# A change to a kernel

A Trainium2 kernel in raw Bass. Each change is traced through the code before it is run; then its result is given, and at the end why.

## The inputs

From the reference program:

~~~python
kernel_name = 'mk_seq_preln_d1_jaxref_r8_cb554c'
_drawn_inputs = setup_inputs
def setup_inputs(seed: int=0):
    np.random.seed(seed)
    _w = jnp.asarray
    def _L0_attn_setup():
        import jax, jax.numpy as jnp
        import numpy as np
        D_MODEL = 256
        N_HEADS = 16
        N_KV = 4
        GROUP = N_HEADS // N_KV
        D_K = D_MODEL // N_HEADS
        D_V = D_MODEL // N_KV
        THETA = 10000.0
        Q_DIM = N_HEADS * D_K
        K_DIM = N_KV * D_K
        V_DIM = N_KV * D_V
        def _apply_rope(t, sin, cos):
            half = t.shape[-1] // 2
            x1, x2 = (t[..., :half], t[..., half:])
            rot = jnp.concatenate([-x2, x1], axis=-1)
            return t * cos + rot * sin
        key = jax.random.key(seed)
        k1, k2, k3 = jax.random.split(key, 3)
        x = jax.random.normal(k1, (2, 256, D_MODEL), dtype=jnp.float32)
        W_attn = jax.random.normal(k2, (D_MODEL, Q_DIM + K_DIM + V_DIM), dtype=jnp.float32) * 0.02
        W_out = jax.random.normal(k3, (N_HEADS * D_V, D_MODEL), dtype=jnp.float32) * 0.02
        b_out = jnp.zeros((D_MODEL,), dtype=jnp.float32)
        return {'x': x, 'W_attn': W_attn, 'W_out': W_out, 'b_out': b_out}
    _L0_attn_in = _L0_attn_setup()
    def _L0_ffn_setup():
        import jax, jax.numpy as jnp
        import numpy as np
        B, S, D, E, R, TOP_K = (4, 512, 256, 6, 16, 2)
        key = jax.random.key(seed)
        ks = jax.random.split(key, 9)
        scale = 0.02
        return {'x': jax.random.normal(ks[0], (B, S, D), dtype=jnp.float32), 'W_base': jax.random.normal(ks[1], (D, D), dtype=jnp.float32) * scale, 'b_base': jax.random.normal(ks[2], (D,), dtype=jnp.float32) * scale, 'A_s': jax.random.normal(ks[3], (D, R), dtype=jnp.float32) * scale, 'B_s': jax.random.normal(ks[4], (R, D), dtype=jnp.float32) * scale, 'A_r': jax.random.normal(ks[5], (E, D, R), dtype=jnp.float32) * scale, 'B_r': jax.random.normal(ks[6], (E, R, D), dtype=jnp.float32) * scale, 'W_router': jax.random.normal(ks[7], (D, E), dtype=jnp.float32) * scale, 'b_router': jax.random.normal(ks[8], (E,), dtype=jnp.float32) * scale}
    _L0_ffn_in = _L0_ffn_setup()
    _d = {'L0_attn_x': _L0_attn_in['x'], 'L0_attn_W_attn': _L0_attn_in['W_attn'], 'L0_attn_W_out': _L0_attn_in['W_out'], 'L0_attn_b_out': _L0_attn_in['b_out'], 'L0_ffn_W_base': _L0_ffn_in['W_base'], 'L0_ffn_b_base': _L0_ffn_in['b_base'], 'L0_ffn_A_s': _L0_ffn_in['A_s'], 'L0_ffn_B_s': _L0_ffn_in['B_s'], 'L0_ffn_A_r': _L0_ffn_in['A_r'], 'L0_ffn_B_r': _L0_ffn_in['B_r'], 'L0_ffn_W_router': _L0_ffn_in['W_router'], 'L0_ffn_b_router': _L0_ffn_in['b_router']}
    _x0 = _d['L0_attn_x']
    _d['L0_attn_x'] = jax.random.normal(jax.random.fold_in(jax.random.key(seed), 1), (4, 1024, 256), dtype=_x0.dtype)
    del _x0
    return _d
def setup_inputs(seed=0):
    import zlib
    import numpy as np
    out = dict(_drawn_inputs(seed))
    spreads = {'L0_attn_b_out': (0.0, 0.718)}
    factors = {'L0_attn_W_attn': 8.0,
     'L0_attn_W_out': 8.0,
     'L0_ffn_b_base': 23.416,
     'L0_ffn_A_r': 7.5,
     'L0_ffn_B_r': 7.496,
     'L0_ffn_W_router': 8.0,
     'L0_ffn_b_router': 36.079,
     'L0_ffn_A_s': 8.0,
     'L0_ffn_B_s': 8.0}
    for name, (base, spread) in spreads.items():
        noise = np.random.default_rng([zlib.crc32(name.encode()), seed]).standard_normal(out[name].shape)
        drawn = base * np.exp(spread * noise) if base else spread * noise
        out[name] = jnp.asarray(drawn.astype(out[name].dtype))
    for name, factor in factors.items():
        out[name] = (out[name] * factor).astype(out[name].dtype)
    return out
~~~

## The kernel

This version passes the check below. Parts that the changes do not touch are left out, as marked.

~~~python
from contextlib import ExitStack, contextmanager
import concourse.bass as bass
from concourse import mybir
F32 = mybir.dt.float32
BF16 = mybir.dt.bfloat16
ALU = mybir.AluOpType
ACT = mybir.ActivationFunctionType
AX = mybir.AxisListType
P = 128
B, L, D = 4, 1024, 256
HEADS, KV = 16, 4
HPG = HEADS // KV
DK, DV = D // HEADS, D // KV
QK = HEADS * DK + KV * DK
QKV = QK + KV * DV
DC = D // P
TILES = B * L // P
TPB = L // P
HALF = TPB // 2
HT = HALF * P
GROUPS = B * KV
EPS = 1e-5
SCALE = DK ** -0.5
RUNS = ((0, 3, 0, 0), (3, 2, 1, 0), (5, 1, 2, 0))
SLOTS = 6
PARTS = 3
PC = -(-PARTS * QK // P)
PC_ROWS = PARTS * QK - (PC - 1) * P
KS = SLOTS * DK
NSH = 3
E, R, TOP_K = 6, 16, 2
NLR = R + E * R
# ... lines 33 to 38 left out
FSET = 2
SETS = TILES // FSET
FREE = 2
# ... lines 42 to 46 left out
def layer_kernel(nc, x, w_attn, w_out, b_out, w_base, b_base, a_s, b_s, a_r, b_r,
# ... lines 48 to 50 left out
    with ExitStack() as ctx:
        def sb(name, shape, dt=F32):
            return ctx.enter_context(nc.sbuf_tensor(name, shape, dt))
        def sem(name):
            return ctx.enter_context(nc.semaphore(name))
        qk_dram = nc.dram_tensor("qk_parts", [B, PARTS * QK, L], BF16).ap()
        v_dram = nc.dram_tensor("v_rows", [B, KV, P, TPB * DV], F32).ap()
        xs = sb("xs", [P, TILES, D])
        wa = sb("wa", [P, DC, QKV])
        wf = sb("wf", [P, DC, NF])
        wlr = sb("wlr", [NLR + 1, D])
        bo_row = sb("bo_row", [P, D])
        br_row = sb("br_row", [P, E])
        rope_sb = sb("rope_sb", [P, TPB, 2, DK])
        id32 = sb("id32", [P, P])
        id16 = sb("id16", [P, P], BF16)
        before_sb = sb("before_sb", [P, E * E])
        stats = sb("stats", [P, 4, 6])
        moments = sb("moments", [P, 4, 2])
        var_eps = sb("var_eps", [P, 4])
        rstd = sb("rstd", [P, 4])
        neg_half = sb("neg_half", [P, 2])
        xhat = sb("xhat", [P, 4, D])
        xhat_t = sb("xhat_t", [P, 4, DC, P])
        qk = sb("qk", [P, 2, QK])
        rope_c = sb("rope_c", [P, 2, QK])
        rope_s = sb("rope_s", [P, 2, QK])
        qkr = sb("qkr", [P, QK])
        rest = sb("rest", [P, QK])
        parts = sb("parts", [P, 2, PARTS * QK], BF16)
        parts_t = sb("parts_t", [P, 2, PC, HT], BF16)
        v_out = sb("v_out", [P, 2, KV, HALF * DV])
        q3 = [sb(f"q3_{e}", [P, HPG, L], BF16) for e in range(2)]
        k3 = [sb(f"k3_{e}", [P, L], BF16) for e in range(2)]
# ... lines 85 to 108 left out
        apart = sem("apart")
        ps = ctx.enter_context(nc.psum_tensor("ps", [P, 8, 512], F32))
        first_in = sem("first_in")
        weights_in = sem("weights_in")
        x_in = [sem(f"x_in{e}") for e in range(2)]
        consts = sem("consts")
        a_scaled = sem("a_scaled")
        a_norm = sem("a_norm")
        a_var = sem("a_var")
        a_rstd = sem("a_rstd")
        a_xhat = sem("a_xhat")
        a_xt = sem("a_xt")
# ... lines 121 to 123 left out
        a_v = sem("a_v")
        a_rope = sem("a_rope")
        a_roped = sem("a_roped")
        a_part0 = sem("a_part0")
        a_rest = sem("a_rest")
        a_part1 = sem("a_part1")
        a_split = sem("a_split")
        a_partt = sem("a_partt")
        a_kept = sem("a_kept")
# ... lines 133 to 140 stand in the diff
            for u in range(-lead, 0):
                step(0, u)
            with rounds(nc, eng, B - 1, 1) as b:
                for u in range(TPB):
                    step(b, u)
            for u in range(TPB):
# ... lines 147 to 152 stand in the diff
            by_part = qk_dram[b].rearrange("(k r) t -> k r t", k=PARTS)
            for slot, n, qp, kp in RUNS:
                rows = slice(slot * DK, (slot + n) * DK)
                q_rows = by_part[qp:qp + 1, bass.ts(g, DK * HPG), :].rearrange("k (d h) t -> k d (h t)", h=HPG)
                k_rows = by_part[kp:kp + n, HEADS * DK:QK, :].rearrange("k (d h) t -> k d h t", h=KV)[:, :, g, :]
                sp.dma_start(q3[e][rows, :, :].rearrange("r h t -> r (h t)"),
                             q_rows.to_broadcast([n, DK, HPG * L])).then_inc(done, 16)
                sp.dma_start(k3[e][rows, :], k_rows).then_inc(done, 16)
            sp.dma_start(vg[e][:, :, :].rearrange("p k e -> p (k e)"), v_dram[b, g, :, :]).then_inc(done, 16)
        def fetch_wo(sp, i, e):
            sp.dma_start(wo[e][:, :, :],
                         w_out[bass.ts(i % KV, HPG * DV), :].rearrange("(q p) n -> p q n", p=P)
                         ).then_inc(wo_loaded[e], 16)
        with nc.Block() as block:
            @block.sync
            def _(sp):
# ... lines 169 to 196 stand in the diff
                    half_row(b, 1)
                for par in range(2):
                    sp.wait_ge(a_stored[par], 1 + 16 * nstores)
                for i in range(2):
# ... lines 201 to 212 stand in the diff
                    xv, cv, sv = (a[:, p, :].rearrange("p (h i) -> p h i", i=DK) for a in (qk, rope_c, rope_s))
                    def table(k, lo, hi):
                        return rope_sb[:, u:u + 1, k, lo:hi].to_broadcast([P, nh, hi - lo])
                    pool.wait_ge(a_qk, FREE + t + 1)
                    pool.wait_ge(a_roped, FREE + t - 1)
                    nc.gpsimd.tensor_tensor(cv, xv, table(0, 0, DK), ALU.mult).then_inc(a_rope, 1)
                    nc.gpsimd.tensor_tensor(sv[:, :, 0:half], xv[:, :, half:DK], table(1, 0, half),
                                            ALU.mult).then_inc(a_rope, 1)
                    nc.gpsimd.tensor_tensor(sv[:, :, half:DK], xv[:, :, 0:half], table(1, half, DK),
# ... lines 222 to 232 stand in the diff
                        nc.gpsimd.tensor_tensor(rstd[:, slot], var_eps[:, slot], neg_half[:, 0:1],
                                                ALU.pow).then_inc(a_rstd, 1)
# ... lines 235 to 299 stand in the diff
                    rows = slice(c * P, (c + 1) * P)
                    load(wf[:, c, 0:D], w_base[rows, :], weights_in)
                    load(wf[:, c, D + R:D + NLR].rearrange("p (e r) -> p e r", r=R),
                         a_r[:, rows, :].rearrange("e p r -> p e r"), weights_in)
                load(wf[:, :, D:D + R], a_s.rearrange("(c p) r -> p c r", p=P), weights_in)
                load(wf[:, :, D + NLR:NF], w_router.rearrange("(c p) e -> p c e", p=P), weights_in)
# ... lines 306 to 311 stand in the diff
                act.sem_inc(a_kept, 2 * FREE)
                for e in range(2):
                    act.sem_inc(a_stored[e], 1)
                def step(b, u):
                    t = TPB * b + u
                    p = u % 2
                    if exists(t):
                        par, cols = u // HALF, slice(u % HALF * P, (u % HALF + 1) * P)
                        act.wait_ge(a_partt, FREE + t + 1)
                        if u % HALF == 0:
                            act.wait_ge(a_stored[par], 1 + 16 * nstores * b)
                        bank = ps[:, bank_pt + p, :].bitcast(BF16).rearrange("p (c n) -> p c n", n=P)
                        nc.scalar.copy(parts_t[:, par, 0:PC - 1, cols], bank[:, 0:PC - 1, :]).then_inc(a_kept, 1)
                        nc.scalar.copy(parts_t[0:PC_ROWS, par, PC - 1, cols],
                                       bank[0:PC_ROWS, PC - 1, :]).then_inc(a_kept, 1)
                    if exists(t + 4):
                        act.wait_ge(a_xt, FREE + t + 5)
                        act.wait_ge(a_proj, FREE + t + 3)
                        nc.scalar.copy(xhat_t[:, p].rearrange("p c n -> p (c n)"),
                                       ps[:, bank_xt + p, 0:D]).then_inc(a_xts, 1)
                    if exists(t + 3):
                        row, v = b + (u + 3) // TPB, (u + 3) % TPB
                        vpar, vu = v // HALF, v % HALF
                        act.wait_ge(a_proj, FREE + t + 4)
                        act.wait_ge(a_rope, 3 * FREE + 3 * (t + 2))
                        nc.scalar.copy(qk[:, 1 - p, :], ps[:, bank_qk + 1 - p, 0:QK]).then_inc(a_qk, 1)
                        if vu == 0:
                            act.wait_ge(a_stored[vpar], 1 + 16 * nstores * row)
                        nc.scalar.copy(v_out[:, vpar].rearrange("p g (n e) -> p g n e", e=DV)[:, :, vu, :],
                                       ps[:, bank_v + 1 - p, 0:D].rearrange("p (g e) -> p g e", e=DV)
                                       ).then_inc(a_v, 1)
                pipelined(act, step, 4)
                act.wait_ge(weights_in, 16 * nweights)
            @block.tensor
            def _(pe):
# ... lines 347 to 354 stand in the diff
                    if exists(t):
                        pe.wait_ge(a_split, t + 1)
                        pe.wait_ge(a_kept, 2 * FREE + 2 * (t - 1))
                        bank = ps[:, bank_pt + p, :].bitcast(BF16)
                        for c in range(PC):
                            n = min(P, PARTS * QK - c * P)
                            mm = nc.tensor.transpose(bank[0:n, c * P:(c + 1) * P],
                                                     parts[:, p, c * P:c * P + n], id16[:, :])
                        mm.then_inc(a_partt, 1)
                    if exists(t + 4):
                        pe.wait_ge(a_xhat, t + 5)
                        pe.wait_ge(a_xts, FREE + t + 3)
                        for c in range(DC):
                            mm = nc.tensor.transpose(ps[:, bank_xt + p, c * P:(c + 1) * P],
                                                     xhat[:, p, c * P:(c + 1) * P], id32[:, :])
                        mm.then_inc(a_xt, 1)
                    if exists(t + 3):
                        pe.wait_ge(a_xts, FREE + t + 4)
                        pe.wait_ge(a_qk, FREE + t + 2)
                        pe.wait_ge(a_v, FREE + t + 2)
                        for bank, lo, hi in ((bank_qk, 0, QK), (bank_v, QK, QKV)):
                            for c in range(DC):
                                mm = nc.tensor.matmul(ps[:, bank + 1 - p, 0:hi - lo], xhat_t[:, 1 - p, c, :],
                                                      wa[:, c, lo:hi], start=(c == 0), stop=(c == DC - 1))
                        mm.then_inc(a_proj, 1)
# ... lines 380 to 382 left out
        b_exp1 = sem("b_exp1")
        b_ln = sem("b_ln")
        b_chain = sem("b_chain")
        b_parts = sem("b_parts")
        b_misc = sem("b_misc")
        b_read = sem("b_read")
        b_rows = sem("b_rows")
        b_shift = sem("b_shift")
        b_s2 = sem("b_s2")
        b_exp2 = sem("b_exp2")
        b_pv = sem("b_pv")
        b_ctx = sem("b_ctx")
        bank_s1, bank_s2, bank_ctx, bank_misc = 0, 4, 6, 7
        nchain = 4
        with nc.Block() as block:
            def body(eng, step):
# ... lines 399 to 407 left out
            def used(i, what):
                gone = isinstance(i, int) and (i >= GROUPS or i == GROUPS - 1 and what == (2, 1))
                return NMISC * i - 1 + uses.index(what) - (1 if gone else 0)
            def projected(step, i, e, s):
                for half, k, after in ((0, 0, 1), (0, 1, 2), (1, 0, 5), (1, 1, 7)):
                    if (s - after) % TPB == 0:
                        blk = (s - after) // TPB - 1
                        if blk >= 0:
                            step(i, e, blk, half, k, used(i, (blk, half)))
                        elif not (isinstance(i, int) and i == 0):
                            step(i - 1, 1 - e, blk + 4, half, k, used(i, (blk, half)))
            def last(i):
# ... lines 420 to 422 left out
            def tile_at(i, e, n):
                if last(i) and n >= STEPS:
                    return None
                return (e + n // STEPS) % 2, n % STEPS // TPB, n % TPB
            @block.sync
            def _(sp):
                def put_shift(i, e, pair):
                    sp.wait_ge(b_rows, 2 * i + pair + 1)
                    sp.sem_inc(apart, 1)
                    for h in range(2):
                        sp.dma_start(q3[e][KS:KS + NSH, 2 * pair + h, :],
                                     shift_rows[pair][h * NSH:(h + 1) * NSH, :]).then_inc(b_shift, 16)
                def group(i, e, first=False):
                    if not first and not last(i):
                        sp.wait_ge(b_misc, NMISC * i + 1)
                        sp.sem_inc(apart, 1)
                    if not last(i):
                        fetch_wo(sp, i + 1, 1 - e)
                    put_shift(i, e, 1)
                    if not last(i):
                        put_shift(i + 1, 1 - e, 0)
                    if not isinstance(i, int) or i + 2 < GROUPS:
# ... lines 445 to 450 stand in the diff
                group(0, 0, first=True)
                with rounds(nc, sp, GROUPS - 3, 2, start=1) as i1:
                    for e in (1, 0):
                        group(i1 + (1 - e), e)
# ... lines 455 to 457 left out
            def _(pe):
                pe.sem_inc(b_pv, RING)
                def scores_max(j, e, h, qt, slots=2):
# ... lines 461 to 463 left out
                    for k in range(2):
                        mm = nc.tensor.matmul(ps[:, pair_bank + k, :], q3[e][0:KS, h, qt * P:(qt + 1) * P],
                                              k3[e][0:KS, k * HT:(k + 1) * HT], start=True, stop=True)
                    mm.then_inc(b_s1, 1)
                def shift_rows_t(unit, use, pair):
                    pe.wait_ge(b_parts, unit + 1)
                    pe.wait_ge(b_read, use)
                    rows = ps[0:2 * NSH, bank_misc, :].bitcast(BF16)
                    for qt in range(TPB):
                        mm = nc.tensor.transpose(rows[:, qt * P:(qt + 1) * P],
                                                 shift_parts[:, qt].rearrange("p h k -> p (h k)"), id16[:, :])
                    mm.then_inc(b_misc, 1)
                def scores(i, e, s):
# ... lines 477 to 480 left out
                    for h in range(2):
                        mm = nc.tensor.matmul(ps[:, bank_s2 + h, :], k3[e][0:KS + NSH, kt * P:(kt + 1) * P],
                                              q3[e][0:KS + NSH, 2 * pair + h, qh * HT:(qh + 1) * HT],
                                              start=True, stop=True)
                    mm.then_inc(b_s2, 1)
                def context(i, e, s):
                    kt = s % TPB
                    pe.wait_ge(b_exp2, STEPS * i + s + 1)
                    if kt == 0:
                        pe.wait_ge(b_ctx, 1 + 4 * i + s // TPB)
                    for h in range(2):
                        mm = nc.tensor.matmul(ps[h * DV:(h + 1) * DV, bank_ctx, :], vg[e][:, kt, :],
                                              probs[:, s % RING, h, :], start=(kt == 0), stop=(kt == TPB - 1))
                    mm.then_inc(b_pv, 1)
                def project(i, e, blk, half, k, use):
                    if k == 0:
                        pe.wait_ge(b_read, use)
# ... lines 498 to 502 left out
                    mm = nc.tensor.matmul(ps[:, bank_misc, k * D:(k + 1) * D],
                                          ctx_t[:, pair, qt * P:(qt + 1) * P],
                                          wo[e][:, pair, :], start=True, stop=True)
                    if k == 1:
                        mm.then_inc(b_misc, 1)
# ... lines 508 to 533 left out
            def _(act):
                act.sem_inc(b_exp1, FREE)
# ... lines 536 to 566 left out
            def _(dve):
                dve.sem_inc(b_ctx, 1)
# ... lines 569 to 574 left out
                def split_shift(unit, pair):
# ... lines 576 to 579 left out
                    nc.vector.tensor_tensor(shift[:, :], negm[:, pair, :], lnden[:, pair, :],
                                            ALU.subtract).then_inc(b_chain, 1)
# ... lines 582 to 584 left out
                    nc.vector.tensor_tensor(by_head[1], by_head[0], out_part[0], ALU.subtract).then_inc(b_chain, 1)
# ... lines 586 to 588 left out
                    nc.vector.tensor_tensor(out_part[2], by_head[1], out_part[1], ALU.subtract).then_inc(b_parts, 1)
                def copy_rows(unit, use, pair):
                    dve.wait_ge(b_misc, use + 1)
                    nc.vector.tensor_copy(shift_rows[pair][:, :],
                                          ps[0:2 * NSH, bank_misc, :].bitcast(BF16)).then_inc(b_read, 1)
                    dve.wait_ge(b_read, use + 1)
                    dve.sem_inc(b_rows, 1)
                def keep_context(i, s):
                    pair, qh = s // 16, s // TPB % 2
                    dve.wait_ge(b_pv, RING + STEPS * i + s + 1)
                    nc.vector.tensor_copy(ctx_t[:, pair, qh * HT:(qh + 1) * HT],
                                          ps[:, bank_ctx, :]).then_inc(b_ctx, 1)
                def add_output(i, e, blk, half, k, use):
                    if k == 0:
                        return
                    dve.wait_ge(b_misc, use + 1)
# ... lines 605 to 610 stand in the diff
                        copy_rows(2 * i + 1, used(i, "shift"), 1)
                    if s == 29 and not last(i):
# ... lines 613 to 618 stand in the diff
                        split_shift(2 * i + 2, 0)
                    if s > 0:
                        projected(add_output, i, e, s - 1)
                    elif not (isinstance(i, int) and i == 0):
                        projected(add_output, i - 1, 1 - e, STEPS - 1)
                    if s % TPB == TPB - 1:
                        keep_context(i, s)
                for j in range(LEAD):
                    row_max(j, 0, j // TPB, j % TPB, slots=3 if j < LEAD - 3 else 2)
# ... lines 628 to 633 left out
                for s in range(TPB):
# ... lines 635 to 649 left out
        c_out = sem("c_out")
        c_y = sem("c_y")
        c_stored = [sem(f"c_stored{q}") for q in range(2)]
        bank_ff, bank_cxt, bank_ht = 0, 4, 6
        ngate = 10
        with nc.Block() as block:
# ... lines 656 to 663 left out
            def real(k):
                return not isinstance(k, int) or 0 <= k < SETS
            @block.sync
            def _(sp):
                for q in range(2):
                    sp.sem_inc(c_stored[q], 1)
# ... lines 670 to 676 stand in the diff
                    sp.wait_ge(c_stored[q], 1 + 16 * SETS // 2)
            @block.gpsimd
            def _(pool):
                def step(k, q):
                    if real(k + 4):
                        slots = slice(FSET * q, FSET * (q + 1))
                        pool.wait_ge(c_var, k + 5)
                        nc.gpsimd.tensor_tensor(rstd[:, slots], var_eps[:, slots], neg_half[:, :],
                                                ALU.pow).then_inc(c_rstd, 1)
# ... lines 686 to 692 stand in the diff
                def aggregate(k, q, u):
                    slot = FSET * q + u
                    dve.wait_ge(c_norm, 2 * FSET * k + FSET + u)
                    dve.sem_inc(apart, 1)
                    nc.vector.bn_aggr(moments[:, slot, :], stats[:, slot, :]).then_inc(c_norm, 1)
                def variance(k, q):
                    slots = slice(FSET * q, FSET * (q + 1))
                    dve.wait_ge(c_norm, 2 * FSET * (k + 1))
                    nc.vector.tensor_scalar(var_eps[:, slots], moments[:, slots, 1], EPS, None,
                                            ALU.add).then_inc(c_var, 1)
                def norm(k, q, u):
                    slot = FSET * q + u
                    if u == 0:
                        dve.wait_ge(c_rstd, k + 1)
# ... lines 707 to 718 stand in the diff
                    wide, pairs = [P, FSET, E], [P, FSET, E, E]
                    done = ngate * k
                    if real(k):
                        dve.wait_ge(c_ff, FREE + k + 1)
                        nc.vector.tensor_tensor(lg[:, q], ff[:, :, D + NLR:NF],
                                                br_row[:, :].unsqueeze(1).to_broadcast(wide),
                                                ALU.add).then_inc(c_gate, 1)
                    if real(k + 4):
                        statistics(k + 4, q, 0)
                    if real(k):
                        dve.wait_ge(c_gate, done + 1)
                        nc.vector.tensor_reduce(lmax[:, q], lg[:, q], AX.X, ALU.max).then_inc(c_gate, 1)
                    if real(k + 4):
                        statistics(k + 4, q, 1)
                    if real(k):
                        dve.wait_ge(c_gate, done + 2)
                        nc.vector.tensor_tensor(lexp[:, q], lg[:, q], lmax[:, q].unsqueeze(2).to_broadcast(wide),
                                                ALU.subtract).then_inc(c_shifted, 1)
                    if real(k + 4):
# ... lines 738 to 747 stand in the diff
                        dve.wait_ge(c_gate, done + 3)
                        nc.vector.reciprocal(linv[:, q], lsum[:, q]).then_inc(c_gate, 1)
                        dve.wait_ge(c_gate, done + 4)
                        nc.vector.tensor_tensor(gates[:, q], lexp[:, q],
                                                linv[:, q].unsqueeze(2).to_broadcast(wide),
                                                ALU.mult).then_inc(c_gate, 1)
                    if real(k + 3):
                        norm(k + 3, 1 - q, 0)
                    if real(k):
                        dve.wait_ge(c_gate, done + 5)
                        other = gates[:, q].unsqueeze(2).to_broadcast(pairs)
                        own = gates[:, q].unsqueeze(3).to_broadcast(pairs)
                        nc.vector.tensor_tensor(cge[:, q], other, own, ALU.is_ge)
                        nc.vector.tensor_tensor(cgt[:, q], other, own, ALU.is_gt).then_inc(c_gate, 1)
                    if real(k + 3):
                        norm(k + 3, 1 - q, 1)
                    if real(k):
                        dve.wait_ge(c_gate, done + 6)
                        nc.vector.tensor_tensor(cge[:, q], cge[:, q], cgt[:, q], ALU.subtract).then_inc(c_gate, 1)
                        dve.wait_ge(c_gate, done + 7)
                        tie = before_sb[:, :].rearrange("p (e j) -> p e j", j=E).unsqueeze(1).to_broadcast(pairs)
                        nc.vector.tensor_tensor(cge[:, q], cge[:, q], tie, ALU.mult).then_inc(c_gate, 1)
# ... lines 770 to 772 left out
                        nc.vector.tensor_tensor(cgt[:, q], cgt[:, q], cge[:, q], ALU.add).then_inc(c_gate, 1)
                        dve.wait_ge(c_gate, done + 9)
                        nc.vector.tensor_reduce(rank[:, q], cgt[:, q], AX.X, ALU.add).then_inc(c_gate, 1)
                        dve.wait_ge(c_gate, done + 10)
                        nc.vector.scalar_tensor_tensor(out=wexp[:, q], in0=rank[:, q], scalar=float(TOP_K),
                                                       in1=gates[:, q], op0=ALU.is_lt,
                                                       op1=ALU.mult).then_inc(c_wexp, 1)
                        dve.wait_ge(c_wexp, k + 1)
                        nc.vector.tensor_tensor(hw[:, q, :, R:NLR].rearrange("p f (e r) -> p f e r", r=R),
                                                h_routed.rearrange("p f (e r) -> p f e r", r=R),
                                                wexp[:, q].unsqueeze(3).to_broadcast([P, FSET, E, R]),
                                                ALU.mult).then_inc(c_hw, 1)
                pipelined_sets(dve, step)
            @block.scalar
            def _(act):
                act.sem_inc(c_xts, FREE)
                act.sem_inc(c_hts, FREE)
# ... lines 790 to 796 stand in the diff
                        act.wait_ge(c_shifted, k + 1)
                        nc.scalar.activation(lexp[:, q], lexp[:, q], ACT.Exp).then_inc(c_exp, 1)
                    if real(k + 2):
                        act.wait_ge(c_xt, FREE + k + 3)
                        act.wait_ge(c_ff, FREE + k + 1)
                        nc.scalar.copy(xhat_t[:, FSET * q:FSET * (q + 1)].rearrange("p f c n -> p (f c n)"),
                                       ps[:, bank_cxt + q, :]).then_inc(c_xts, 1)
                pipelined_sets(act, step)
            @block.tensor
            def _(pe):
# ... lines 807 to 813 stand in the diff
                        pe.wait_ge(c_hts, FREE + k - 2)
                        for f in range(FSET):
                            mm = nc.tensor.transpose(ps[0:NLR + 1, bank_ht + 1 - q, f * P:(f + 1) * P],
                                                     hw[:, 1 - q, f, :], id32[:, :])
                        mm.then_inc(c_ht, 1)
                    if real(k + 2):
                        pe.wait_ge(c_xhat, FSET * (k + 3))
                        pe.wait_ge(c_xts, FREE + k + 1)
                        for u in range(FSET):
                            for c in range(DC):
                                mm = nc.tensor.transpose(
                                    ps[:, bank_cxt + q, (u * DC + c) * P:(u * DC + c + 1) * P],
                                    xhat[:, FSET * q + u, c * P:(c + 1) * P], id32[:, :])
                        mm.then_inc(c_xt, 1)
                    if real(k - 1):
                        pe.wait_ge(c_hts, FREE + k)
# ... lines 830 to 840 stand in the diff
                                                      wf[:, c, :], start=(c == 0), stop=(c == DC - 1))
                        mm.then_inc(c_ff, 1)
                pipelined_sets(pe, step)
_INS = ['L0_attn_x', 'L0_attn_W_attn', 'L0_attn_W_out', 'L0_attn_b_out', 'L0_ffn_W_base', 'L0_ffn_b_base',
        'L0_ffn_A_s', 'L0_ffn_B_s', 'L0_ffn_A_r', 'L0_ffn_B_r', 'L0_ffn_W_router', 'L0_ffn_b_router']
def kernel(**inputs):
# ... lines 847 to 851 left out
    inv_freq = (f32(1.0) / _np.power(f32(10000.0), _np.arange(0, DK, 2, dtype=f32) / f32(DK))).astype(f32)
# ... lines 853 to 855 left out
    table = _np.ascontiguousarray(table.reshape(TPB, P, 2, DK).transpose(1, 0, 2, 3)).astype(f32)
    before = _np.broadcast_to(_np.tril(_np.ones((E, E), f32), -1).reshape(1, E * E), (P, E * E))
    consts = {"rope": table, "ident": _np.eye(P, dtype=f32), "before": _np.ascontiguousarray(before)}
    nc = _bacc.Bacc("TRN2", target_bir_lowering=False, num_devices=1)
    arrays, args = {}, []
    for name, a in [(n, _np.ascontiguousarray(inputs[n])) for n in _INS] + list(consts.items()):
        arrays[f"in_{name}_dram"] = a
        args.append(nc.dram_tensor(f"in_{name}_dram", a.shape, _mybir.dt.from_np(a.dtype), kind="ExternalInput").ap())
    args.append(nc.dram_tensor("out_0_dram", (B, L, D), F32, kind="ExternalOutput").ap())
# ... lines 865 to 867 left out
~~~

## The check

Each version is built for the chip and then run in the instruction-level simulator with its race detector on. The run must end, and the outputs must be finite and agree with the reference within bounds. A version can fail by a data race, a semaphore race, a deadlock, NaN or inf, wrong values, a read of memory that it has not written, or a refusal by the build. The simulator fills memory that was never written with NaN and refuses most reads of bytes that still belong to an earlier tile.

## Change 1, to the kernel above

~~~diff
--- before.py
+++ after.py
@@ -133,8 +133,8 @@
         a_stored = [sem(f"a_stored{e}") for e in range(2)]
         b_loaded = [sem(f"b_loaded{e}") for e in range(2)]
         wo_loaded = [sem(f"wo_loaded{e}") for e in range(2)]
-        nfirst = 4
-        nweights = 2 + 2 * DC + 5
+        nfirst = 3
+        nweights = 3 + 2 * DC + 5
         nstores = 3
         bank_xt, bank_qk, bank_v, bank_pt = 0, 2, 4, 6
         def pipelined(eng, step, lead):
@@ -147,6 +147,21 @@
                 step(B - 1, u)
         def exists(t):
             return not isinstance(t, int) or 0 <= t < TILES
+        def store(sp, b, par):
+            hb = 2 * b + par
+            sp.wait_ge(a_kept, 2 * FREE + 2 * HALF * (hb + 1))
+            sp.sem_inc(apart, 1)
+            sp.wait_ge(a_v, FREE + HALF * (hb + 1))
+            sp.sem_inc(apart, 1)
+            cols = slice(par * HT, (par + 1) * HT)
+            full = (PC - 1) * P
+            sp.dma_start(qk_dram[b, 0:full, cols].rearrange("(c p) t -> p c t", p=P),
+                         parts_t[:, par, 0:PC - 1, :]).then_inc(a_stored[par], 16)
+            sp.dma_start(qk_dram[b, full:PARTS * QK, cols],
+                         parts_t[0:PC_ROWS, par, PC - 1, :]).then_inc(a_stored[par], 16)
+            vcols = slice(par * HALF * DV, (par + 1) * HALF * DV)
+            sp.dma_start(v_dram[b, :, :, vcols].rearrange("g p n -> p g n"),
+                         v_out[:, par, :, :]).then_inc(a_stored[par], 16)
         def fetch(sp, i, e):
             b, g = i // KV, i % KV
             done = b_loaded[e]
@@ -169,28 +184,14 @@
                 def load_x(hb, par):
                     sp.dma_start(xs[:, bass.ts(hb, HALF), :],
                                  x_t[:, bass.ts(hb, HALF), :]).then_inc(x_in[par], 16)
-                def store(b, par):
-                    hb = 2 * b + par
-                    sp.wait_ge(a_kept, 2 * FREE + 2 * HALF * (hb + 1))
-                    sp.sem_inc(apart, 1)
-                    sp.wait_ge(a_v, FREE + HALF * (hb + 1))
-                    sp.sem_inc(apart, 1)
-                    cols = slice(par * HT, (par + 1) * HT)
-                    full = (PC - 1) * P
-                    sp.dma_start(qk_dram[b, 0:full, cols].rearrange("(c p) t -> p c t", p=P),
-                                 parts_t[:, par, 0:PC - 1, :]).then_inc(a_stored[par], 16)
-                    sp.dma_start(qk_dram[b, full:PARTS * QK, cols],
-                                 parts_t[0:PC_ROWS, par, PC - 1, :]).then_inc(a_stored[par], 16)
-                    vcols = slice(par * HALF * DV, (par + 1) * HALF * DV)
-                    sp.dma_start(v_dram[b, :, :, vcols].rearrange("g p n -> p g n"),
-                                 v_out[:, par, :, :]).then_inc(a_stored[par], 16)
                 def half_row(b, par, last=False):
                     if not last:
                         sp.wait_ge(x_in[par], 16 * (b + 1))
                         sp.sem_inc(apart, 1)
                         load_x(2 * b + par + 2, par)
-                    store(b, par)
+                    store(sp, b, par)
                 load_x(0, 0)
+                sp.wait_ge(x_in[0], 16)
                 load_x(1, 1)
                 with rounds(nc, sp, B - 1, 1) as b:
                     half_row(b, 0)
@@ -201,12 +202,12 @@
                     fetch(sp, i, i)
                 fetch_wo(sp, 0, 0)
                 half_row(B - 1, 0, last=True)
-                half_row(B - 1, 1, last=True)
             @block.gpsimd
             def _(pool):
                 pool.sem_inc(a_rope, 3 * FREE)
-                pool.wait_ge(consts, 5)
-                pool.wait_ge(first_in, 16 * nfirst)
+                for e in range(2):
+                    nc.gpsimd.memset(k3[e][KS:P, :], 1.0).then_inc(consts, 1)
+                pool.wait_ge(consts, 4)
                 nh, half = QK // DK, DK // 2
                 def rotate(t, u):
                     p = u % 2
@@ -222,11 +223,10 @@
                                             ALU.mult).then_inc(a_rope, 1)
                 def step(b, u):
                     t = TPB * b + u
+                    if isinstance(b, int) and t == -2:
+                        pool.wait_ge(first_in, 16 * nfirst)
                     if exists(t + 2):
                         rotate(t + 2, (u + 2) % TPB)
-                    if exists(t + 5):
-                        pool.wait_ge(a_xhat, t + 6)
-                        nc.gpsimd.tensor_tensor(xs[:, t + 5, :], xs[:, t + 5, :], bo_row[:, :], ALU.add)
                     if exists(t + 6):
                         slot = slice((u + 6) % 4, (u + 6) % 4 + 1)
                         pool.wait_ge(a_var, t + 7)
@@ -235,65 +235,64 @@
                 pipelined(pool, step, 6)
             @block.vector
             def _(dve):
-                for e in range(2):
-                    nc.vector.memset(k3[e][KS:P, :], 1.0).then_inc(consts, 1)
                 nc.vector.memset(hw[:, :, :, NLR:NLR + 1], 1.0).then_inc(consts, 1)
                 nc.vector.memset(neg_half[:, :], -0.5).then_inc(consts, 1)
-                dve.wait_ge(first_in, 16 * nfirst)
-                nc.vector.tensor_copy(id16[:, :], id32[:, :]).then_inc(consts, 1)
-                nc.vector.tensor_scalar(wa[:, :, 0:HEADS * DK], wa[:, :, 0:HEADS * DK], SCALE, None,
-                                        ALU.mult).then_inc(a_scaled, 1)
                 dve.sem_inc(a_roped, FREE)
-                def statistics(t, p):
-                    nc.vector.bn_stats(stats[:, p, :], xs[:, t, :]).then_inc(a_norm, 1)
-                    dve.wait_ge(a_norm, 2 * t + 1)
-                    dve.sem_inc(apart, 1)
-                    nc.vector.bn_aggr(moments[:, p, :], stats[:, p, :]).then_inc(a_norm, 1)
-                    dve.wait_ge(a_norm, 2 * t + 2)
-                    nc.vector.tensor_scalar(var_eps[:, p:p + 1], moments[:, p, 1:2], EPS, None,
-                                            ALU.add).then_inc(a_var, 1)
-                def norm(t, slot, p):
-                    dve.wait_ge(a_rstd, t + 1)
-                    dve.wait_ge(a_xt, FREE + t - 1)
-                    nc.vector.tensor_scalar(xhat[:, p, :], xs[:, t, :], moments[:, slot, 0:1],
-                                            rstd[:, slot:slot + 1], ALU.subtract, ALU.mult).then_inc(a_xhat, 1)
-                def split(t, p):
-                    part = [parts[:, p, k * QK:(k + 1) * QK] for k in range(PARTS)]
-                    dve.wait_ge(a_rope, 3 * FREE + 3 * (t + 1))
-                    by_dim = qkr[:, :].rearrange("p (b i h) -> p b h i", i=DK, h=HPG)
-                    c, s = (a[:, p, :].rearrange("p (b h i) -> p b h i", i=DK, h=HPG) for a in (rope_c, rope_s))
-                    nc.vector.tensor_tensor(by_dim, c, s,
-                                            ALU.add).then_inc(a_roped, 1)
-                    dve.wait_ge(a_roped, FREE + t + 1)
-                    dve.wait_ge(a_partt, FREE + t - 1)
-                    nc.vector.tensor_copy(part[0], qkr[:, :]).then_inc(a_part0, 1)
-                    dve.wait_ge(a_part0, t + 1)
-                    nc.vector.tensor_tensor(rest[:, :], qkr[:, :], part[0], ALU.subtract).then_inc(a_rest, 1)
-                    dve.wait_ge(a_rest, t + 1)
-                    nc.vector.tensor_copy(part[1], rest[:, :]).then_inc(a_part1, 1)
-                    dve.wait_ge(a_part1, t + 1)
-                    nc.vector.tensor_tensor(part[2], rest[:, :], part[1], ALU.subtract).then_inc(a_split, 1)
                 def step(b, u):
                     t = TPB * b + u
-                    if exists(t + 5):
-                        norm(t + 5, (u + 5) % 4, (u + 5) % 2)
-                    if exists(t + 6):
-                        row, v = b + (u + 6) // TPB, (u + 6) % TPB
-                        if v % HALF == 0:
-                            dve.wait_ge(x_in[v // HALF], 16 * (row + 1))
-                        statistics(t + 6, v % 4)
-                    if exists(t + 1):
-                        split(t + 1, (u + 1) % 2)
+                    split, norm, new = exists(t + 1), exists(t + 5), exists(t + 6)
+                    p, slot, new_slot = (u + 1) % 2, (u + 5) % 4, (u + 6) % 4
+                    part = [parts[:, p, k * QK:(k + 1) * QK] for k in range(PARTS)]
+                    if isinstance(b, int) and t == -4:
+                        dve.wait_ge(first_in, 16 * nfirst)
+                        nc.vector.tensor_copy(id16[:, :], id32[:, :]).then_inc(a_scaled, 1)
+                        nc.vector.tensor_scalar(wa[:, :, 0:HEADS * DK], wa[:, :, 0:HEADS * DK], SCALE, None,
+                                                ALU.mult).then_inc(a_scaled, 1)
+                    if split:
+                        dve.wait_ge(a_rope, 3 * FREE + 3 * (t + 2))
+                        by_dim = qkr[:, :].rearrange("p (b i h) -> p b h i", i=DK, h=HPG)
+                        c, s = (a[:, p, :].rearrange("p (b h i) -> p b h i", i=DK, h=HPG) for a in (rope_c, rope_s))
+                        nc.vector.tensor_tensor(by_dim, c, s, ALU.add).then_inc(a_roped, 1)
+                    if norm:
+                        dve.wait_ge(a_rstd, t + 6)
+                        dve.wait_ge(a_xt, FREE + t + 4)
+                        nc.vector.tensor_scalar(xhat[:, 1 - u % 2, :], xs[:, t + 5, :], moments[:, slot, 0:1],
+                                                rstd[:, slot:slot + 1], ALU.subtract, ALU.mult).then_inc(a_xhat, 1)
+                    if split:
+                        dve.wait_ge(a_roped, FREE + t + 2)
+                        dve.wait_ge(a_partt, FREE + t)
+                        nc.vector.tensor_copy(part[0], qkr[:, :]).then_inc(a_part0, 1)
+                    if new:
+                        if (u + 6) % HALF == 0:
+                            row, half = b + (u + 6) // TPB, (u + 6) % TPB // HALF
+                            dve.wait_ge(x_in[half], 16 * (row + 1))
+                        nc.vector.bn_stats(stats[:, new_slot, :], xs[:, t + 6, :]).then_inc(a_norm, 1)
+                    if split:
+                        dve.wait_ge(a_part0, t + 2)
+                        nc.vector.tensor_tensor(rest[:, :], qkr[:, :], part[0], ALU.subtract).then_inc(a_rest, 1)
+                    if new:
+                        dve.wait_ge(a_norm, 2 * t + 13)
+                        dve.sem_inc(apart, 1)
+                        nc.vector.bn_aggr(moments[:, new_slot, :], stats[:, new_slot, :]).then_inc(a_norm, 1)
+                    if split:
+                        dve.wait_ge(a_rest, t + 2)
+                        nc.vector.tensor_copy(part[1], rest[:, :]).then_inc(a_part1, 1)
+                    if new:
+                        dve.wait_ge(a_norm, 2 * t + 14)
+                        nc.vector.tensor_scalar(var_eps[:, new_slot:new_slot + 1], moments[:, new_slot, 1:2], EPS,
+                                                None, ALU.add).then_inc(a_var, 1)
+                    if split:
+                        dve.wait_ge(a_part1, t + 2)
+                        nc.vector.tensor_tensor(part[2], rest[:, :], part[1], ALU.subtract).then_inc(a_split, 1)
                 pipelined(dve, step, 6)
             @block.scalar
             def _(act):
-                nc.scalar.preload_act_table_set("natural_log_exp_and_others")
                 def load(dst, src, done):
                     act.dma_start(dst, src).then_inc(done, 16)
                 load(wa[:, :, :], w_attn.rearrange("(c p) n -> p c n", p=P), first_in)
                 load(id32[:, :], ident, first_in)
                 load(rope_sb[:, :, :, :], rope, first_in)
-                load(bo_row[:, :], b_out.partition_broadcast(P), first_in)
+                load(bo_row[:, :], b_out.partition_broadcast(P), weights_in)
                 load(br_row[:, :], b_router.partition_broadcast(P), weights_in)
                 load(before_sb[:, :], before, weights_in)
                 for c in range(DC):
@@ -306,6 +305,7 @@
                 load(wlr[0:R, :], b_s, weights_in)
                 load(wlr[R:NLR, :], b_r.rearrange("e r d -> (e r) d"), weights_in)
                 act.dma_start(wlr[NLR:NLR + 1, :], b_base.unsqueeze(0)).then_inc(weights_in, 16)
+                nc.scalar.preload_act_table_set("natural_log_exp_and_others")
                 act.sem_inc(a_xts, FREE)
                 act.sem_inc(a_qk, FREE)
                 act.sem_inc(a_v, FREE)
@@ -347,8 +347,7 @@
                 pe.sem_inc(a_xt, FREE)
                 pe.sem_inc(a_proj, FREE)
                 pe.sem_inc(a_partt, FREE)
-                pe.wait_ge(consts, 5)
-                pe.wait_ge(a_scaled, 1)
+                pe.wait_ge(a_scaled, 2)
                 def step(b, u):
                     t = TPB * b + u
                     p = u % 2
@@ -445,6 +444,7 @@
                         sp.wait_ge(b_pv, RING + STEPS * (i + 1))
                         sp.sem_inc(apart, 1)
                         fetch(sp, i + 2, e)
+                store(sp, B - 1, 1)
                 for par in range(2):
                     sp.wait_ge(a_stored[par], 1 + 16 * nstores * B)
                 put_shift(0, 0, 0)
@@ -605,6 +605,9 @@
                     rows = xs[:, bass.ds(i // KV * TPB + blk % 2 * HALF + 2 * half, 2), :]
                     nc.vector.tensor_tensor(rows, rows, ps[:, bank_misc, :].rearrange("p (k d) -> p k d", k=2),
                                             ALU.add).then_inc(b_read, 1)
+                def add_bias(i):
+                    rows = xs[:, bass.ts(i, 2), :]
+                    nc.vector.tensor_tensor(rows, rows, bo_row[:, :].unsqueeze(1).to_broadcast([P, 2, D]), ALU.add)
                 def step(i, e, s):
                     ahead = tile_at(i, e, s + LEAD)
                     if s == 13:
@@ -613,6 +616,8 @@
                         copy_rows(2 * i + 2, used(i, "next shift"), 0)
                     if ahead is not None:
                         row_max(STEPS * i + s + LEAD, *ahead)
+                    if s == 21:
+                        add_bias(i)
                     if s == 10:
                         split_shift(2 * i + 1, 1)
                     if s == 26 and not last(i):
@@ -670,7 +675,7 @@
                 with rounds(nc, sp, SETS, 2) as k2:
                     for q in range(2):
                         k = k2 + q
-                        sp.wait_ge(c_y, FREE + k + 1)
+                        sp.wait_ge(c_y, FSET * (FREE + k + 1))
                         sp.sem_inc(apart, 1)
                         sp.dma_start(out_t[:, bass.ts(k, FSET), :], y[:, q]).then_inc(c_stored[q], 16)
                 for q in range(2):
@@ -686,7 +691,7 @@
                 pipelined_sets(pool, step)
             @block.vector
             def _(dve):
-                dve.sem_inc(c_y, FREE)
+                dve.sem_inc(c_y, FSET * FREE)
                 def statistics(k, q, u):
                     slot = FSET * q + u
                     nc.vector.bn_stats(stats[:, slot, :], xs[:, FSET * k + u, :]).then_inc(c_norm, 1)
@@ -707,12 +712,12 @@
                         dve.wait_ge(c_xt, FREE + k - 1)
                     nc.vector.tensor_scalar(xhat[:, slot, :], xs[:, FSET * k + u, :], moments[:, slot, 0:1],
                                             rstd[:, slot:slot + 1], ALU.subtract, ALU.mult).then_inc(c_xhat, 1)
-                def add_paths(k, q):
-                    dve.wait_ge(c_out, FREE + k + 1)
-                    dve.wait_ge(c_stored[q], 1 + 16 * (k // 2))
-                    nc.vector.tensor_tensor(y[:, q], xs[:, bass.ts(k, FSET), :],
-                                            ps[:, bank_ff + FSET * q:bank_ff + FSET * (q + 1), 0:D],
-                                            ALU.add).then_inc(c_y, 1)
+                def add_paths(k, q, u):
+                    dve.wait_ge(c_out, FSET * (FREE + k) + u + 1)
+                    if u == 0:
+                        dve.wait_ge(c_stored[q], 1 + 16 * (k // 2))
+                    nc.vector.tensor_tensor(y[:, q, u, :], xs[:, FSET * k + u, :],
+                                            ps[:, bank_ff + FSET * q + u, 0:D], ALU.add).then_inc(c_y, 1)
                 def step(k, q):
                     ff = ps[:, bank_ff + FSET * q:bank_ff + FSET * (q + 1), :]
                     h_shared, h_routed = ff[:, :, D:D + R], ff[:, :, D + R:D + NLR]
@@ -738,10 +743,12 @@
                         aggregate(k + 4, q, 0)
                         aggregate(k + 4, q, 1)
                     if real(k - 1):
-                        add_paths(k - 1, 1 - q)
+                        add_paths(k - 1, 1 - q, 0)
                     if real(k):
                         dve.wait_ge(c_exp, k + 1)
                         nc.vector.tensor_reduce(lsum[:, q], lexp[:, q], AX.X, ALU.add).then_inc(c_gate, 1)
+                    if real(k - 1):
+                        add_paths(k - 1, 1 - q, 1)
                     if real(k + 4):
                         variance(k + 4, q)
                     if real(k):
@@ -790,7 +797,7 @@
                 def step(k, q):
                     if real(k - 1):
                         act.wait_ge(c_ht, FREE + k)
-                        act.wait_ge(c_out, FREE + k - 2)
+                        act.wait_ge(c_out, FSET * (FREE + k - 2))
                         nc.scalar.copy(hw_t[:, 1 - q].rearrange("p f n -> p (f n)"),
                                        ps[0:NLR + 1, bank_ht + 1 - q, 0:FSET * P]).then_inc(c_hts, 1)
                     if real(k):
@@ -807,7 +814,7 @@
                 pe.sem_inc(c_xt, FREE)
                 pe.sem_inc(c_ff, FREE)
                 pe.sem_inc(c_ht, FREE)
-                pe.sem_inc(c_out, FREE)
+                pe.sem_inc(c_out, FSET * FREE)
                 def step(k, q):
                     if real(k - 1):
                         pe.wait_ge(c_hw, 2 * k)
@@ -830,11 +837,11 @@
                         for f in range(FSET):
                             mm = nc.tensor.matmul(ps[:, bank_ff + FSET * (1 - q) + f, 0:D], hw_t[:, 1 - q, f, :],
                                                   wlr[:, :], start=False, stop=True, skip_group_check=True)
-                        mm.then_inc(c_out, 1)
+                            mm.then_inc(c_out, 1)
                     if real(k + 1):
                         pe.wait_ge(c_xts, FREE + k + 2)
-                        pe.wait_ge(c_y, FREE + k)
                         for u in range(FSET):
+                            pe.wait_ge(c_y, FSET * (FREE + k - 1) + u + 1)
                             for c in range(DC):
                                 mm = nc.tensor.matmul(ps[:, bank_ff + FSET * (1 - q) + u, 0:NF],
                                                       xhat_t[:, FSET * (1 - q) + u, c, :],
~~~

### Trace

1. Hunks, in order.
 - `nfirst` goes 4→3 and `nweights` gains one. `store` is hoisted and takes `sp`.
 - SP block 1: a wait on `x_in[0]`. The last `half_row(B - 1, 1)` goes.
 - Pool: `k3` memsets, `consts` 5→4, a late `first_in` wait, and the `xs += bo_row` add removed.
 - DVE block 1: statistics, norm and split are interleaved. `id16` and the `wa` scaling move to t=-4, both on `a_scaled`.
 - ACT: `bo_row` moves to `weights_in`; the table preload moves later. PE waits `a_scaled` 2.
 - SP block 2: `store(sp, B - 1, 1)`. DVE block 2: `add_bias(i)` at `s == 21`.
 - Block 3: `c_out` and `c_y` count per tile; `add_paths` takes `u`.

2. Load counts. `first_in` is raised by `wa`, `id32` and `rope_sb`: 48 = 16·3. `bo_row` joins `br_row` and `before_sb`, hence 3 + 2·DC + 5. ACT still ends block 1 on `weights_in`, so `bo_row` is resident before block 2. These agree.

3. `consts`. Two Pool memsets plus two DVE memsets give 4, and Pool waits for all 4, so no subset can satisfy the wait. `neg_half` is covered before the first `pow`. `k3[e][KS:P, :]` is partitions 96–127 of SBUF in bf16, legal on GpSimd. The fetches write partitions 0–95, which are disjoint. PE's first use of row 96 comes in block 2, after Pool's wait and the chain through `a_rstd`. Closed.

4. Could Pool read `rope_sb` too early? Prologue steps run t=-6..-1. The first `rotate` is at t+2=0, that is t=-2, exactly where `pool.wait_ge(first_in, 16 * nfirst)` stands. Earlier steps only do `pow`. Closed.

5. PE reads `id32`, `id16` and scaled `wa` after `a_scaled` 2. Both increments follow DVE's `first_in` wait at t=-4. At t=-5 DVE runs norm(0) with `a_xt` ≥ FREE-1; at t=-4 norm(1) needs FREE+0. At t=-3 norm(2) needs FREE+1, which PE gives from transpose 0. No cycle at start.

6. Renumbered waits in the DVE step, at t=10: split(11) waits `a_rope` 3·FREE+36 (the old 3·(11+1)). Norm(15) waits `a_rstd` 16 and `a_xt` FREE+14, the old t-1. `a_norm` 2·10+13=33 equals 2·16+1. `xhat[:, 1 - u % 2]` is (t+5)%2. Each dependent pair (`qkr`→`part[0]`→`rest`→`part[1]`→`part[2]`; stats→moments→variance) keeps its wait.
 Steady-state cycle? DVE step t needs rotate(t+1) and pow(t+5), both in Pool step t-1. Pool step t needs split(t), in DVE step t-1, and then variance(t+6), in DVE step t. `a_qk` for t+2 comes from ACT step t-1. No wait points forward. Closed.

7. The moved `store`. ACT's row 3, half 1 writes wait 1+16·3·3 on `a_stored[1]`, supplied by rows 0–2 in block 1. The block 1 fetches are groups 0 and 1, row 0 only. In block 2 the `a_kept` and `a_v` counts are already complete, and SP waits 1+16·3·4 directly after. Row 3 is fetched only later. Any aliasing of `parts_t` would be in left-out lines. On the printed lines it closes.

8. Block 3. `c_out` starts at 4; for k=5, u=0 the wait is 2·7+1=15, met by the first of set 5's two increments. ACT's FSET·(FREE+k-2) is the old bound scaled. PE filling set k+1 waits `c_y` FSET·(FREE+k-1)+u+1, exactly `add_paths(k-1, u)`, which frees that bank. The u=0 read and the f=1 matmul lie in different banks. SP waits FSET·(FREE+k+1), both halves of `y`. `c_stored` at u=0 covers u=1 on the same queue. DVE's `c_exp` wait between the two adds depends on `c_shifted`, already issued. Closed.

9. `add_bias(i)`: coverage. i=0..15 at tiles 2i, 2i+1 makes 32 tiles, each once; values are right if ordered. The operand is SBUF with a broadcast, legal. The add carries no increment. `add_output` also reads and writes `xs` in place. Is each pair on the same rows ordered?
 `projected(add_output, i, e, s - 1)` does work only for k=1, when (s-1)%8 is 2 or 7. In a group that gives s=11 (blk 0, half 0), 16 (0,1), 19 (1,0), 24 (1,1), 27 (2,0). Tiles are 8·(i//4) + blk%2·4 + 2·half.
 i%4=0: tiles +0,+1, written at 11 and 27. Between 11 and 21 the chain `b_read`→PE→`b_misc` in later `add_output`s covers the first; the s=24 add's `b_read` covers the bias before 27. Closed. i%4=1: written at 16; PE's next project waits `b_read`, so the wait at 19 covers it. Closed.

10. i%4=2: tiles +4,+5 are written at s=19 and read at s=21. The only DVE waits between are inside `row_max`, whose matmuls and PE order are partly left out. With two slots, the row_max at 21 seems tied to the row_max at 19, which precedes the add at 19. Not decidable.

11. i%4=3: tiles +6,+7 are written by the bias at 21 and by `add_output` at 24. In a middle group, `row_max` at 22 and 24 with two slots would carry a wait. In the last group, i=15, `tile_at` returns None for s+LEAD ≥ 32. How large is LEAD? `split_shift(2 * i + 1, 1)` at s=10 uses all four heads' maxima, tiles to 31, so LEAD must be about 20 or more; no `row_max` runs at s=21–24.
 The DVE sequence is then: add_bias(15) writes tiles 30,31; `keep_context` at 23; `add_output` at 24 reads and writes 24+4+2=30,31. The wait at 23 is `b_pv`, through PE and ACT exponentials. The wait at 24 is `b_misc`, from a project whose `b_read` wait (k=0) covers only the add at 19. Neither depends on any DVE completion after the bias.

12. Is a same-engine pair without a wait a race? The Trainium skill (VectorE page) says that the DRAIN does not make a same-engine read-after-write safe; it also measures one intervening DVE op as removing the staleness, and `keep_context` intervenes. The chip would probably give right values. The passing code nevertheless places an explicit wait between dependent DVE pairs throughout (`a_norm`, `a_rest`, `c_gate`), and a detector that orders only by semaphores would report this pair.

13. Weighing: the counts, `c_y`/`c_out`, start-up and store hunks close. What remains is `add_bias`, whose write to tiles 30,31 no printed semaphore orders before the last group's add, with a similar doubt at i%4=2. Values would likely still be right, so a failure would be a reported data race. The forecast leans that way, with real doubt about how same-engine pairs are treated.

Verdict before the run: it fails with a data race (chance of passing: 45 in 100).

### Result

The version failed with a data race.

~~~text
RaceCondition: Single-core race (core 0)
READ(xs) without proper synchronization with prior op WRITE(xs) which is DVE instruction #467, but this READ is only synchronized with DVE instructions through #466.
Prior Instruction I-5052 : DVE TensorTensor out=[dt.float32@xs_set:R[DVE_tmp_5059][[8192, 128], [1, 512]]] in=[dt.float32@xs_set:R[DVE_tmp_5059][[8192, 128], [1, 512]], dt.float32@ps_set+3584:[[4096, 128], [1, 512]]] op=AluOpType.add  update:S[b_read]++1
Current Instruction I-5069 : DVE TensorTensor out=[dt.float32@xs_set:R[DVE_tmp_5074][[8192, 128], [1, 512]]] in=[dt.float32@xs_set:R[DVE_tmp_5074][[8192, 128], [1, 512]], dt.float32@bo_row_set:[[256, 128], [0, 2], [1, 256]]] op=AluOpType.add 
~~~

## Trying a fix

Step 10 found it: WRITE #467 (I-5052) is `add_output` at s=19, READ I-5069 `add_bias` at s=21, i%4=2; the read is ordered only through #466. Step 11's pair needs the same cure: order on both sides, which s=12, before the s=13 copy, supplies.

~~~diff
--- before.py
+++ after.py
@@ -608,4 +608,5 @@
                 def add_bias(i):
                     rows = xs[:, bass.ts(i, 2), :]
+                    dve.wait_ge(b_read, used(i, (0, 0)) + 1)
                     nc.vector.tensor_tensor(rows, rows, bo_row[:, :].unsqueeze(1).to_broadcast([P, 2, D]), ALU.add)
                 def step(i, e, s):
@@ -617,5 +618,5 @@
                     if ahead is not None:
                         row_max(STEPS * i + s + LEAD, *ahead)
-                    if s == 21:
+                    if s == 12:
                         add_bias(i)
                     if s == 10:
~~~

The `b_read` wait counts the add at s=11 and, by DVE order, every earlier add. `copy_rows` at s=13 increments `b_read` after the bias, and PE waits for that before the project read at s=16, so later adds follow the bias, also in group 15. The wait needs only an issued DVE increment, so no deadlock arises from it. The order of `uses` rests on left-out lines, and block 3 has not yet run; passing is likely. Chance of passing: 83 in 100.

The patched version passed the check.

The patched version passed, so the added wait is met and no race is reported; it was not run on a chip. The patch cures the fault and keeps the bias on DVE. It gives up only the place at `s == 21`. The run does not prove step 11's pair to be a fault, since no run tested it alone. The forecast took the order of `uses` from left-out lines; the pass agrees with it.

## Why change 1 failed

The deciding rule is in the message: the checker wants synchronization even between a write and a later read on one DVE queue. Before the change, the bias add stood in Pool's first block behind `pool.wait_ge(a_xhat, t + 6)`, a block ahead of the output adds.

The Trainium skill says the DRAIN does not order a read after a write, but measured that one intervening DVE op removes the staleness; `row_max` calls intervene at s = 20 and 21. So a chip would probably be right (not run).

The trace in hindsight. The forecast ranked another pair of the same missing order first: step 11's bias write before the s = 24 add in group 15. The message fits step 10's pair, left "Not decidable", though its remark that `row_max` at 21 reaches back only to 19 fits the message.

Step 9 is false: "that gives s=11 (blk 0, half 0), 16 (0,1), 19 (1,0), 24 (1,1), 27 (2,0)" omits s = 3 and 8, and s = 0 of the next group, which finish the previous group's adds.

Step 13 ranks tiles 30,31 over the pair at i%4=2, which arises already at i = 2.

Steps 10 and 11 leaned on left-out `row_max` and LEAD. The result bears out step 10's doubt. Step 11 is also wrong that `split_shift(2 * i + 1, 1)` uses all four heads' maxima: its printed subtraction reads `negm[:, pair, :]` for pair 1 alone, heads 2 and 3. Those still reach tile 31, so the bound on LEAD stands.

To carry over. When an in-place update moves onto an engine that already updates the same buffer at computed rows, list the step and rows of both for each residue of the loop index. For each order in which they meet, require a semaphore wait or an explicit drain that covers the earlier update, as this checker does even on one DVE queue; a wait that reaches back only to the instruction before it, #466 here, does not order them.
